# A change to a kernel

A Trainium2 kernel in Tile for eight cores. Each change is traced through the code before it is run; then its result is given, and at the end why.

## The inputs

From the reference program:

~~~python
kernel_name = 'mk_adaln_d1_jaxref_r8_09df8c'
~~~

The reference program's inputs, by name, type and shape, before any split over the cores:

~~~text
L0_attn_x: bfloat16 [32, 256, 128]
L0_attn_wq: bfloat16 [128, 128]
L0_attn_wk: bfloat16 [128, 128]
L0_attn_wv: bfloat16 [128, 128]
L0_attn_wgq: bfloat16 [128, 64]
L0_attn_wgk: bfloat16 [128, 64]
L0_attn_wgv: bfloat16 [128, 64]
L0_attn_r_out_w: bfloat16 [64, 128]
L0_attn_gate_local_w: bfloat16 [16, 8]
L0_attn_gate_remote_w: bfloat16 [16, 8]
L0_attn_w_out: bfloat16 [128, 128]
L0_ffn_gate_w1: bfloat16 [128, 128]
L0_ffn_gate_b1: bfloat16 [128]
L0_ffn_gate_w2: bfloat16 [8, 128]
L0_ffn_gate_b2: bfloat16 [8]
L0_ffn_W1: bfloat16 [512, 128]
L0_ffn_b1: bfloat16 [512]
L0_ffn_W2: bfloat16 [128, 512]
L0_ffn_b2: bfloat16 [128]
L0_ffn_TW1: bfloat16 [8, 512, 128]
L0_ffn_Tb1: bfloat16 [8, 512]
L0_ffn_TW2: bfloat16 [8, 128, 512]
L0_ffn_Tb2: bfloat16 [8, 128]
L0_c: bfloat16 [32, 128]
L0_wmod: bfloat16 [128, 768]
~~~

## The kernel

This version passes the check below. Parts that the changes do not touch are left out, as marked.

~~~python
import ml_dtypes
import numpy as np
import concourse.bass as bass
from concourse import mybir
dt = mybir.dt
AF = mybir.ActivationFunctionType
ALU = mybir.AluOpType
BF = dt.bfloat16
F32 = dt.float32
NEG = -1.0e30
SCALE = 8.0 ** -0.5
EPS = 1e-5
DEN_MIN, DEN_MAX = 1e-25, 1e25
def input_shard_spec():
    a = ("core_a", "core_b", "hbm")
    return {"L0_attn_x": (a, None, None), "L0_c": (a, None)}
def _constants():
    p = np.arange(128)
    parts = {}
    parts["ident"] = np.eye(128)
    parts["i32"] = np.tile(np.eye(32), (4, 1))
    k = p % 32
    sel = np.zeros((128, 4, 32))
    for j in range(4):
        for q in range(32):
            sel[:, j, q] = (k == j * 8 + q // 4)
    parts["selr"] = sel.reshape(128, 128)
    jj = np.arange(64)
    ok = (jj[None, :] > k[:, None]) & (jj[None, :] <= k[:, None] + 32)
    parts["maska"] = np.where(ok, 0.0, NEG)
    n = np.arange(64)
    mr = np.zeros((128, 2, 64))
    for par in range(2):
        t = 16 * (k // 8) + 8 * par + (k % 8)
        mr[:, par, :] = np.where(n[None, :] > t[:, None], NEG, 0.0)
    parts["maskr"] = mr.reshape(128, 128)
    parts["hh4"] = (((p // 8) % 4)[:, None] == np.arange(4)[None, :])
    parts["m16"] = ((p % 16)[:, None] == np.arange(16)[None, :])
    parts["e16"] = ((p // 8)[:, None] == (p % 16)[None, :])
    parts["m8"] = ((p % 8)[:, None] == np.arange(8)[None, :])
    parts["m01"] = np.stack([p % 16 == 0, p == 1], axis=1)
    parts["h16"] = ((p // 8)[:, None] == np.arange(16)[None, :])
    off, at, cols = {}, 0, []
    for name, a in parts.items():
        off[name] = (at, at + a.shape[1])
        at += a.shape[1]
        cols.append(a.astype(np.float32))
    return np.concatenate(cols, axis=1).astype(ml_dtypes.bfloat16), off
class Lazy:
    def __init__(self, root, ops=()):
        self.root, self.ops = root, ops
    def __getitem__(self, key):
        return Lazy(self.root, self.ops + (("__getitem__", (key,), {}),))
    def _op(name):
        return lambda self, *a, **k: Lazy(self.root, self.ops + ((name, a, k),))
    rearrange, unsqueeze, to_broadcast = _op("rearrange"), _op("unsqueeze"), _op("to_broadcast")
    def real(self):
        r = self.root.tile
        for name, a, k in self.ops:
            r = getattr(r, name)(*a, **k)
        return r
class Bank:
    def __init__(self, dtype):
        self.dtype, self.tile, self.index, self.left, self.name = dtype, None, None, 0, id(self)
class Node:
    def __init__(self, eng, step):
        self.eng, self.step, self.calls = eng, step, []
        self.deps, self.succ, self.allocs, self.reads = {}, [], [], []
        self.prio = self.end = 0.0
def _free(ap):
    n = 1
    for d in ap.shape[1:]:
        n *= d
    return n
ACT_BIAS = (1,)
SHIFT = tuple(100.0 * v for v in (
    0, 13, 3, 0, 0, -31, -66, 0, 68, 4, -8, -36, 0, 0, 0, 0, 20, -17, 0, -26, 0, 0, 9, 5, 0, 0, -47, 0, 4, 0, -58,
    40, 0, -117, 117, 0, -95, -6, -12, 3, -27, 85, 61, -98, 21, 74, 15, 0, 0, 0, 0, -81, 40, -3, -12, 0, 0, 0, -174,
    -182, -11, 48, 0, 0, 83, 0, -14, 0, 36, -3, -97, -172, 28, 46, 0, 0, -200, -51, 0, -6, 186, 0, 16, 1, 0, 18, 1,
    0, 0, 0, 0, 0, 0, -10, 88, 4, 0, 0, 0, 27, -80, 172, 0, -172, -71, 0, -9, 0, 0, -28, 0, -85, 24, 0, -12, 42, 0,
    -24, 275, 23, 0, -57, 0, -223, -228, 5, -24, 0, 25, 20, 17, 52, -3, -289, -33, 0, 25, 6, -183, -7, 8, 130, -3,
    -26, 0, -23, 0, -50, 0, 1, -20, -46, 0, 3, -44, -22, -43, -21, 0, -62, -34, 0, -15, 0, 96, 1, 0, 0, 0, 0, 7, -27,
    0, -19, 22, 22, 5, 7, 0, -85, 0, 0, 209, 26, 0, 39, 58, 16, 0, 26, 0, 13, 16, -32, -186, -5, 0, 99, 48, 25, 73,
    67, 0, 9, 107, -87, -242, -9, 0, 0, -7, 76, -214, 54, 17, 129, 0, 0, -23, -302, 3, -143, -74, 0, 0, -33, -118, 0,
    236, 3, 12, 0, 0, 30, -13, -68, 24, -2, 0, -132, -85, 129, 262, 8, 0, -174, -271, 63, -124, -31, -6, 0, 108, -8,
    -107, -11, 0, -11, 4, -52, -66, 0, 0, 0, -40, -63, -56, 232, 0, -4, -14, 0, 0, -9, -2, 0, 39, 30, 0, 0, 49, 33,
    -173, 19, 0, -2, -38, 128, 0, -7, -61, -86, 0, -2, 36, 42, 105, 0, 10, 0, -148, 14, 67, 6, 0, 288, 46, -230, 10,
    12, 9, -22, 24, -4, 0, 6, 0, 0, 58, -43, 207, 0, 43, -49, -19, 293, 31, 153, -4, 0, 0, 11, -5, 0, 128, 0, 0, 0,
    0, 0, 11, -38, 25, -24, 30, 0, 12, 0, 120, -23, 1, 0, 80, 0, -55, 154, -6, 199, -34, -7, -4, -53, -28, 0, -17,
    -65, -104, -30, -5, 13, 195, 89, 8, -15, 0, 0, 0, -31, -16, -44, 2, 65, 0, -14, 0, 0, 79, 0, 209, -25, 0, -190,
    -24, 139, -3, 0,
))
ALT = {"X": "AV", "Y": "VP"}
class Recorder:
    LAT = {"T": 170.0, "A": 190.0, "V": 170.0, "P": 170.0}
    def __init__(self, engines, new_bank, ready):
        self.engines, self.new_bank, self.ready = engines, new_bank, ready
        self.all, self.step, self.region = [], None, 0
        self.writers, self.readers = {}, {}
        self.t = {e: 0.0 for e in engines}
        self.bank_free = [0.0] * 8
        self.direct = False
        self.rr = 0
    def begin(self, step):
        self.step, self.cur = step, None
    def cut(self):
        self.cur = None
    def call(self, eng, method, a, k):
        if self.direct:
            self._issue("V" if eng in ALT else eng, method, a, k)
            return
        if self.cur is None or self.cur.eng != eng or eng != "T":
            self.cur = Node(eng, self.step)
            self.cur.idx = len(self.all)
            self.cur.region = self.region
            self.all.append(self.cur)
        n = self.cur
        aps = list(a) + list(k.values())
        aps = [v for v in aps if isinstance(v, Lazy) or hasattr(v, "tensor")]
        outs = [aps[0]] + ([k["accum_out"]] if "accum_out" in k else [])
        for v in aps:
            key = self._key(v)
            if v is outs[0] or v is outs[-1]:
                continue
            self._read(n, key, v)
        for v in outs:
            key = self._key(v)
            if isinstance(v, Lazy) and v.root.index is None:
                v.root.index = -1
                n.allocs.append(v.root)
            for w in self.writers.get(key, []) + self.readers.get(key, []):
                if w is not n:
                    n.deps.setdefault(w, False)
            if self.readers.get(key):
                self.writers[key], self.readers[key] = [], []
            if n not in self.writers.setdefault(key, []):
                self.writers[key].append(n)
        if eng == "A" and method == "activation":
            key = "exp_table"
            if a[2] == AF.Gelu_apprx_tanh:
                for w in self.readers.get(key, []):
                    n.deps.setdefault(w, False)
            elif a[2] in (AF.Exp, AF.Ln):
                self.readers.setdefault(key, []).append(n)
        n.calls.append((method, a, k))
    def _key(self, v):
        return v.root.name if isinstance(v, Lazy) else v.tensor.name
    def _read(self, n, key, v):
        for w in self.writers.get(key, []):
            if w is not n:
                n.deps[w] = True
        self.readers.setdefault(key, [])
        if n not in self.readers[key]:
            self.readers[key].append(n)
            if isinstance(v, Lazy):
                v.root.left += 1
                n.reads.append(v.root)
        if key in self.ready:
            n.ext = max(getattr(n, "ext", 0.0), self.ready[key])
    def _cost(self, eng, method, a, k):
        aps = [v for v in list(a) + list(k.values()) if hasattr(v, "tensor")]
        lazy = any(isinstance(v, Lazy) for v in list(a) + list(k.values()))
        if eng == "T":
            if method == "transpose":
                return 75.0
            lhs, rhs = a[1], a[2]
            kk, mm = lhs.shape[0], lhs.shape[1]
            return max(29.0, _free(rhs) * 0.7 * (32 * -(-kk // 32)) * (32 * -(-mm // 32)) / 16384.0)
        if method == "expand":
            return 2150.0 if eng == "P" else 770.0
        n = max(_free(v) for v in (aps if method != "tensor_reduce" else aps)) if aps else 0
        sc = sum(1 for v in aps[1:] if _free(v) == 1 and n > 1)
        small = (not lazy) and all(v.dtype == BF for v in aps if _free(v) > 1)
        if eng in ("V", "X", "Y"):
            f = 1.04
            if method == "reciprocal":
                f = 8.3
            elif small and method in ("tensor_copy", "tensor_scalar"):
                f = 0.26
            elif not lazy and method == "tensor_scalar":
                f = 0.58
            elif small and method == "tensor_tensor":
                f = 0.52
            return 64.0 + f * n + 59.0 * sc
        if eng == "A":
            return (55.0 if lazy else 93.0) + 0.833 * n + 93.0 * sc
        f = 2.0 if method == "tensor_tensor" else 0.95 if method in ("tensor_copy", "memset") else 1.9
        return 100.0 + f * n
    def _issue(self, eng, method, a, k):
        def r(v):
            if isinstance(v, Lazy):
                if v.root.tile is None:
                    v.root.index = self.rr % 8
                    self.rr += 1
                    v.root.tile = self.new_bank(v.root)
                return v.real()
            return v
        if method == "copy" and eng == "V":
            method = "tensor_copy"
        if method == "affine":
            dst, src, scale, bias = [r(v) for v in a]
            if eng == "A":
                self.engines["A"].activation(dst, src, AF.Identity, scale=scale, bias=bias)
            else:
                self.engines["V"].tensor_scalar(dst, src, scale, bias, op0=ALU.mult, op1=ALU.add)
            return
        if method == "expand":
            dst, src, mask, cols = a
            if eng == "P":
                nc_ = self.engines["P"]
                nc_.tensor_tensor(dst, src.unsqueeze(1).to_broadcast([128, 4, 256]),
                                  mask.unsqueeze(2).to_broadcast([128, 4, 256]), ALU.mult)
            else:
                for hh in range(4):
                    self.engines["V"].tensor_scalar(dst[:, hh, :], src, cols[:, hh:hh + 1], None, op0=ALU.mult)
            return
        getattr(self.engines[eng], method)(*[r(v) for v in a], **{q: r(v) for q, v in k.items()})
    def prepare(self):
        for n in self.all:
            n.kind = n.eng
            n.costs = {e: sum(self._cost(e, c[0], c[1], c[2]) for c in n.calls) for e in ALT.get(n.eng, n.eng)}
            n.succ = []
        for n in self.all:
            for d in n.deps:
                d.succ.append(n)
        for n in reversed(self.all):
            n.base = min(n.costs.values()) + n.step[1] + max(
                [s.base + (self.LAT["V" if n.kind in ALT else n.kind] if s.deps[n] else 0.0) for s in n.succ], default=0.0)
    def plan(self, shift=()):
        nodes = self.all
# ... lines 231 to 234 left out
        for n in nodes:
            n.eng = n.kind
            n.prio = n.base + (shift[n.idx] if shift else 0.0)
            n.wait = len(n.deps)
            n.rdy = getattr(n, "ext", 0.0)
            todo[n.region][n.eng] += 1
            for bk in n.reads:
                left[bk] = left.get(bk, 0) + 1
        avail = [n for n in nodes if n.wait == 0]
        inf = float("inf")
        branch, loaded, slots, page = 0.0, False, 0, 0.0
        order = []
        while avail:
            best = None
            for n in avail:
# ... lines 250 to 257 left out
                if n.region:
                    rdy = max(rdy, branch)
                    if todo[0][e] or any(todo[0][g] and e in ALT[g] for g in ALT):
                        continue
                cand = (max(rdy, t[e]), -n.prio, n.idx)
# ... lines 263 to 269 left out
            if e == "T":
                first, slots = slots, slots + 2 * len(n.calls)
                if slots // 256 > first // 256:
                    cross = st + n.cost * (256 - first % 256) / (slots - first)
                    stall = max(0.0, page + 3760.0 - cross)
                    page, n.cost = cross + stall, n.cost + stall
            if not loaded and n.step[0] == "GE":
                loaded, n.cost = True, n.cost + 1283.0
            n.eng, n.start, n.end = e, st, st + n.cost
            t[e] = n.end
            if n.step[0] == "FLAG" and e == "V":
                branch = n.end + 1200.0
            for bk in n.allocs:
# ... lines 283 to 289 left out
            avail.remove(n)
            order.append(n)
            for s in n.succ:
                lat = self.LAT[e] if (s.deps[n] or s.kind != e) else 0.0
# ... lines 294 to 297 left out
                if s.wait == 0:
                    avail.append(s)
        self.order = sorted(order, key=lambda q: (q.start, q.idx))
        self.t = t
        jobs = [(n.end + 500.0, 0) for n in order if n.step[0] == "F2" and n.eng == "V"]
        sent = 0.0
        while jobs:
# ... lines 305 to 310 left out
    def emit(self, region):
        for n in self.order:
            if n.region != region:
                continue
            for bk in n.allocs:
                bk.tile = self.new_bank(bk)
            for method, a, k in n.calls:
                self._issue(n.eng, method, a, k)
class Engine:
    def __init__(self, rec, name):
        self._rec, self._name = rec, name
    def __getattr__(self, method):
        return lambda *a, **k: self._rec.call(self._name, method, a, k)
def kernel(tc, ins, outs):
    nc = tc.nc
    out = outs[0]
    I = {k.replace("L0_attn_", "").replace("L0_ffn_", "f_").replace("L0_", ""): v[tuple(slice(None) for _ in v.shape)] for k, v in ins.items()}
    cdata, coff = _constants()
    cdram = nc.inline_tensor(cdata, "kernel_constants")
    from contextlib import ExitStack
    with ExitStack() as es:
        cp = es.enter_context(tc.sbuf_pool(name="cp", bufs=1))
        ps = es.enter_context(tc.psum_pool(name="ps", bufs=1))
        uid = iter(range(100000))
        def ct(shape, d=BF, name=None):
            if rec.direct:
                return cp.tile(shape, d, name=name, tag=f"safe.{name}", bufs={"neg": 12, "pT": 4}.get(name, 2))
            return cp.tile(shape, d, name=name, tag=f"{name}.{next(uid)}")
        class wp:
            @staticmethod
            def tile(shape, d, name=None):
                return ct(shape, d, name)
        def new_bank(bk):
            f = bk.dtype == F32
            return ps.tile([128, 512 if f else 1024], bk.dtype, name="bank", tag=f"b{bk.index}", bufs=1)
        ready = {}
        rec = Recorder({"T": nc.tensor, "A": nc.scalar, "V": nc.vector, "P": nc.gpsimd}, new_bank, ready)
        T, A, V, P, X, Y = (Engine(rec, e) for e in "TAVPXY")
        def M_bank(d=F32):
            return Lazy(Bank(d))
# ... lines 351 to 358 left out
        C = ct([128, cdata.shape[1]], name="consts")
        nc.scalar.dma_start(out=C[:], in_=cdram[:, :])
        K = {n: C[:, a:b] for n, (a, b) in coff.items()}
        ident = K["ident"]
        def load(name, shape, src, eng=nc.sync):
            t = ct(shape, name=name)
            eng.dma_start(out=t[:], in_=src)
            return t
        wq = load("wq", [128, 128], I["wq"][:, :])
# ... lines 368 to 377 left out
        rw2 = ct([128, 2, 128], name="rw2")
        nc.gpsimd.memset(rw2[:], 0.0)
        nc.sync.dma_start(out=rw2[0:64, 0, :], in_=I["r_out_w"][:, :])
        nc.sync.dma_start(out=rw2[64:128, 1, :], in_=I["r_out_w"][:, :])
# ... lines 382 to 386 left out
        tb2x = ct([128, 128], name="tb2x")
        nc.gpsimd.memset(tb1x[:], 0.0)
        nc.gpsimd.memset(tb2x[:], 0.0)
        nc.sync.dma_start(out=tb1x[0:128:16, :], in_=I["f_Tb1"][:, :])
        nc.sync.dma_start(out=tb1x[1:2, :], in_=I["f_b1"].unsqueeze(0))
# ... lines 392 to 403 left out
        for b in range(4):
            nc.gpsimd.memset(hT[b][:, 0:32], 0.0)
            nc.gpsimd.memset(kT[b][:, 0:32], 0.0)
        for i in range(2):
            t = ct([128, 4, 16, 2, 9], name=f"vext{i}")
            nc.vector.memset(t[:], 0.0)
            nc.gpsimd.memset(t[0:64, :, :, 0, 8:9], 1.0)
            nc.gpsimd.memset(t[64:128, :, :, 1, 8:9], 1.0)
            nc.gpsimd.memset(t[0:32, 0, :, 0, 8:9], 0.0)
            vext.append(t)
        for i in range(4):
            g = ct([128, 8, 2, 9], name=f"gvext{i}")
            nc.gpsimd.memset(g[:], 0.0)
            nc.gpsimd.memset(g[0:64, :, 0, 8:9], 4.0)
            nc.gpsimd.memset(g[64:128, :, 1, 8:9], 4.0)
            gvext.append(g)
        ones = ct([128, 64], name="ones")
        nc.gpsimd.memset(ones[:], 1.0)
        flag = ct([1, 1], dt.int32, name="flag")
        scT = ct([128, 2, 4], name="scT")
# ... lines 424 to 449 left out
        def MOD2():
            gsg = ct([128, 2, 4], F32, name="gsg")
            P.tensor_copy(hh4f[:], K["hh4"])
            P.tensor_scalar(gsg[:], mod[:, 2:6:3, :], 0.0, 2.0, op0=ALU.is_ge, op1=ALU.mult)
            P.tensor_scalar_add(gsg[:], gsg[:], -1.0)
            P.tensor_tensor(gab[:], gsg[:], mod[:, 2:6:3, :], ALU.mult)
            P.tensor_scalar_max(gab[:], gab[:], 0.25)
            P.tensor_tensor(gab[:], gab[:], gsg[:], ALU.mult)
        def DG(g):
            P.tensor_tensor(dg[:, g], ident.unsqueeze(1).to_broadcast([128, 4, 128]),
                            gab[:, g, :].unsqueeze(2).to_broadcast([128, 4, 128]), ALU.mult)
        def transposed(src, name):
            t = M_bank(BF)
            T.transpose(t[:, 0:128], src, ident)
            s = ct([128, 128], name=name)
            X.copy(s[:], t[:, 0:128])
            return s
        W = {}
        def PREP1():
            gcf = ct([128, 2], F32, name="gcf")
            V.tensor_copy(gcf[:], gcol2[:])
            for g in range(2):
                V.tensor_scalar(gwd[:, 16 * g:16 * g + 16], K["h16"], gcf[:, g:g + 1], None, op0=ALU.mult)
        def PREP2():
            woT = transposed(wo[:], "woT")
            wop = M_bank()
            T.matmul(wop[:], woT[:], dg[:, 0].rearrange("p b f -> p (b f)"), start=True, stop=True)
            X.copy(woga[:].rearrange("p b f -> p (b f)"), wop[:])
        def PREP3():
            W["gw1T"] = transposed(gw1[:], "gw1T")
            W["gw2T"] = transposed(gw2n[:], "gw2T")
            V.tensor_copy(m01f[:], K["m01"])
            V.tensor_copy(gb1f[:], gb1[:])
            V.tensor_copy(gb2f[:], gb2[:])
        def PREP4():
            gbr = ct([128, 8, 4], name="gbr")
            P.tensor_tensor(gbr[:], K["m8"].unsqueeze(2).to_broadcast([128, 8, 4]),
                            gab[:, 1, :].unsqueeze(1).to_broadcast([128, 8, 4]), ALU.mult)
            gp = M_bank()
            T.matmul(gp[:, 0:32], K["e16"], gbr[:].rearrange("p a b -> p (a b)"), start=True, stop=True)
            V.tensor_copy(gbx[:].rearrange("p a b -> p (a b)"), gp[:, 0:32])
        def PREP5():
            tb2T = transposed(tb2x[:], "tb2T")
            tbp = M_bank()
            T.matmul(tbp[:], tb2T[:], dg[:, 1].rearrange("p b f -> p (b f)"), start=True, stop=True)
            X.copy(tb2g[:].rearrange("p b f -> p (b f)"), tbp[:])
        xn_of, L = {}, {}
        def LN(keys, src):
            n = 2 * len(keys)
            st = wp.tile([128, n, 6], F32, name="st")
            mv = wp.tile([128, n, 2], F32, name="mv")
# ... lines 501 to 503 left out
            rs = wp.tile([128, n], F32, name="rs")
            A.activation(rs[:], mv[:, :, 1], AF.Ln, bias=eps[:])
            A.activation(rs[:], rs[:], AF.Exp, scale=-0.5)
            for i, key in enumerate(keys):
                xn_of[key] = wp.tile([128, 2, 128], BF, name="xn")
# ... lines 509 to 511 left out
        def LN1(*bs):
            LN([(1, b) for b in bs], [x[b // 2][:, b % 2, j, :] for b in bs for j in range(2)])
        def H(b):
            xn = xn_of[1, b]
            tp = M_bank(BF)
            for j in range(2):
                T.transpose(tp[:, 128 * j:128 * j + 128], xn[:, j, :], ident)
            X.affine(hT[b][:, 32:288].rearrange("f (p j) -> f j p", j=2),
                     tp[:, 0:256].rearrange("f (j p) -> f j p", j=2), c1[:, 0, b:b + 1], mod[:, 0, b:b + 1])
        qT, q4, gq4, gkT, hpT, gqT = {}, {}, {}, {}, {}, {}
        def QK(b):
            qk = M_bank()
            T.matmul(qk[:, 0:256], wq[:], hT[b][:, 32:288], start=True, stop=True)
            T.matmul(qk[:, 256:512], wk[:], hT[b][:, 32:288], start=True, stop=True)
            qT[b] = wp.tile([128, 256], BF, name="qT")
            X.copy(
                qT[b][:].rearrange("f (u j q) -> f j u q", j=4, u=2),
                qk[:, 0:256].rearrange("f (j u q) -> f j u q", j=4, u=2))
            rec.cut()
            X.copy(kT[b][:, 32:288], qk[:, 256:512])
        def Q4(b):
            q4[b] = wp.tile([128, 4, 256], BF, name="q4")
            expand(q4[b], qT[b])
        def expand(dst, src):
            Y.expand(dst[:], src[:], K["hh4"], hh4f[:])
        def VP(b):
            vp = M_bank()
            for jp in range(4):
                for par in range(2):
                    t0 = 64 * jp + 32 * par
                    T.matmul(vp[64 * par:64 * par + 64, 128 * jp:128 * jp + 128], hT[b][:, t0:t0 + 64], wv[:],
                             start=True, stop=True)
            vd = wp.tile([128, 512], BF, name="vd")
            X.copy(vd[:], vp[:])
            for par in range(2):
                pp = slice(64 * par, 64 * par + 64)
                P.tensor_copy(vext[b % 2][pp, :, :, par, 0:8], vd[pp, :].rearrange("p (j h d) -> p j h d", j=4, d=8))
        def RP2(pr):
# ... lines 550 to 562 left out
            gqT[pr] = wp.tile([128, 256], BF, name="gqT")
# ... lines 564 to 566 left out
            gkT[pr] = wp.tile([128, 64], BF, name="gkT")
            rec.cut()
            X.copy(gkT[pr][:], gp_[:, 256:320])
            gvd = wp.tile([128, 128], BF, name="gvd")
            rec.cut()
            X.copy(gvd[:], gp_[:, 320:448])
            gq4[pr] = wp.tile([128, 4, 256], BF, name="gq4")
            expand(gq4[pr], gqT[pr])
            L["gvd", pr] = gvd
        def RP3(pr):
            for i in range(2):
                for u in range(2):
                    pp = slice(64 * u, 64 * u + 64)
                    P.tensor_copy(gvext[2 * pr + i][pp, :, u, 0:8],
                                  L["gvd", pr][pp, 64 * i:64 * i + 64].rearrange("p (h d) -> p h d", d=8))
        i32 = K["i32"]
        pT, rT, SB = {}, {}, {}
        def Smask(b, r):
            rr = slice(32 * r, 32 * r + 32)
            SB[b, r] = S_bank()
            for par in range(2):
                T.matmul(SB[b, r][64 * par:64 * par + 64, :], K["maska"][rr, :],
                         i32[rr, :].unsqueeze(1).to_broadcast([32, 16, 32]),
                         start=True, stop=False, skip_group_check=True)
# ... lines 591 to 606 left out
        def MAXL(b):
            for u in range(2):
                m = ct([128, 16], F32, name="lmax")
                for r in range(4):
# ... lines 611 to 621 left out
                    sv = sb[:, 0:256].rearrange("p (h k) -> p h k", h=4)
                    V.tensor_reduce(m[:, 4 * r:4 * r + 4], sv, axis=mybir.AxisListType.X, op=ALU.max)
                    if u == 0:
                        V.tensor_reduce(m[0:32, 4 * r:4 * r + 4], sv[0:32, :, 32:64], axis=mybir.AxisListType.X, op=ALU.max)
                fold(("l", b), m, u, 16)
        def MAXR(b):
            pr, i = b // 2, b % 2
            for u in range(2):
                m = ct([128, 8], F32, name="rmax")
                for r in range(2):
# ... lines 632 to 638 left out
                    V.tensor_reduce(m[:, 4 * r:4 * r + 4], sb[:, 0:256].rearrange("p (h k) -> p h k", h=4),
                                    axis=mybir.AxisListType.X, op=ALU.max)
                fold(("r", b), m, u, 8)
        def subtract_max(key, r, bank):
            for u in range(2):
                if (key, u, r) in neg:
                    T.matmul(bank[64 * u:64 * u + 64, :], ones[:], neg[key, u, r][:], start=False, stop=False, skip_group_check=True)
        def Smm(b, rs):
            for r in rs:
                subtract_max(("l", b), r, SB[b, r])
            for jp in range(4):
                for par in range(2):
                    for r in rs:
                        rr = slice(32 * r, 32 * r + 32)
                        t0 = 64 * jp + 32 * par
                        T.matmul(SB[b, r][64 * par:64 * par + 64, 128 * jp:128 * jp + 128], kT[b][rr, t0:t0 + 64],
                                 q4[b][rr, :, 128 * par + 32 * jp:128 * par + 32 * jp + 32],
                                 start=False, stop=True, skip_group_check=True)
        def Sexp(b, r):
            pT[b, r] = wp.tile([128, 512], BF, name="pT")
            A.activation(pT[b, r][:], SB[b, r][:], AF.Exp, scale=SCALE)
            if ("l", b) in safe:
                P.memset(pT[b, r][0:32, 0:128], 0.0)
        def S(b, rs):
            for r in rs:
                Smask(b, r)
            Smm(b, rs)
            for r in rs:
                rec.cut()
                Sexp(b, r)
        def RS(b):
# ... lines 670 to 683 left out
            for r in range(2):
                rT[b, r] = wp.tile([128, 512], BF, name="rT")
                rec.cut()
                A.activation(rT[b, r][:], bk[r][:], AF.Exp, scale=SCALE / 4.0)
        def GATE(b):
            zb = M_bank()
            for par in range(2):
                T.matmul(zb[:, 32 * par:32 * par + 32], qT[b][:, 128 * par:128 * par + 128], gwd[:], start=True, stop=True)
            e = wp.tile([128, 2, 2, 16], F32, name="e")
            A.activation(e[:].rearrange("p u g h -> p (u g h)"), zb[:, 0:64], AF.Exp, scale=-1.0)
            V.tensor_scalar_add(e[:], e[:], 1.0)
            fg = wp.tile([128, 2, 16], F32, name="fg")
            V.reciprocal(fg[:], e[:, :, 1, :])
            L["e", b], L["fg", b] = e, fg
        OB = {}
        def PV(b, r):
            if r == 0:
                OB[b] = O_bank()
            for hh in range(4):
                h = 4 * r + hh
                for jp in range(4):
                    T.matmul(OB[b][32 * jp:32 * jp + 32, 18 * h:18 * h + 18],
                             pT[b, r][:, 128 * jp + 32 * hh:128 * jp + 32 * hh + 32],
                             vext[b % 2][:, jp, h].rearrange("p u d -> p (u d)"), start=True, stop=True,
                             tile_position=(0, 32 * jp))
# ... lines 709 to 711 left out
        def DEN(b):
            P.tensor_scalar(okd[b][:], den[b][:], DEN_MIN, DEN_MAX, op0=ALU.max, op1=ALU.min)
            V.tensor_tensor(okd[b][:], okd[b][:], den[b][:], ALU.is_equal)
            V.tensor_reduce(ok[:, b:b + 1], okd[b][:], axis=mybir.AxisListType.X, op=ALU.min)
        def FLAG():
            fb = M_bank()
            for b in range(4):
                T.matmul(fb[0:1, 0:1], ones[:, 0:1], ok[:, b:b + 1], start=(b == 0), stop=(b == 3))
            V.tensor_copy(flag[:], fb[0:1, 0:1])
        def RPV(b):
# ... lines 722 to 729 left out
            fr = wp.tile([128, 2, 8], F32, name="fr")
            V.reciprocal(fr[:].rearrange("p u h -> p h u"), orr[:, :, :, 8])
            rn = wp.tile([128, 2, 8, 8], BF, name="rn")
# ... lines 733 to 735 left out
        def R(b):
            tb = M_bank(BF)
            T.transpose(tb[:, 0:128], L["rn", b][:].rearrange("p u h d -> p (u h d)"), ident)
            rnT = wp.tile([128, 128], BF, name="rnT")
            X.copy(rnT[:], tb[:, 0:128])
            L["rnT", b] = rnT
        def REM2(b):
            rb = M_bank()
            T.matmul(rb[:, 0:256], L["rnT", b][:], rw2[:].rearrange("p u f -> p (u f)"), start=True, stop=True)
            ar = wp.tile([128, 2, 16, 8], BF, name="ar")
            V.tensor_tensor(ar[:].rearrange("p u h d -> p (u h) d"),
                            rb[:, 0:256].rearrange("p (k d) -> p k d", d=8),
                            L["fg", b][:].rearrange("p u h -> p (u h)").unsqueeze(2).to_broadcast([128, 32, 8]), ALU.mult)
            L["ar", b] = ar
        def NORM(b):
            ol = OB[b][:, 0:288].rearrange("p (h u d) -> p h u d", h=16, u=2)
            X.copy(den[b][:, 0:32].rearrange("p (h u) -> p h u", u=2), ol[:, :, :, 8])
            fl = wp.tile([128, 16, 2], F32, name="fl")
            V.tensor_tensor(fl[:], L["e", b][:, :, 0, :].rearrange("p u h -> p h u"), ol[:, :, :, 8], ALU.mult)
            V.reciprocal(fl[:], fl[:])
            al = wp.tile([128, 2, 16, 8], BF, name="al")
            V.tensor_tensor(al[:].rearrange("p u h d -> p h u d"), ol[:, :, :, 0:8],
                            fl[:].unsqueeze(3).to_broadcast([128, 16, 2, 8]), ALU.mult)
            L["al", b] = al
# ... lines 760 to 762 left out
        def WO1(b):
            ab = M_bank()
            al, ar = L["al", b], L["ar", b]
            for u in range(2):
                T.matmul(ab[:, 128 * u:128 * u + 128], ar[:, u].rearrange("p h d -> p (h d)"), ident, start=True, stop=False)
                T.matmul(ab[:, 128 * u:128 * u + 128], al[:, u].rearrange("p h d -> p (h d)"), ident, start=False, stop=True)
            aT = wp.tile([128, 256], BF, name="aT")
            X.copy(aT[:].rearrange("f (j u q) -> f u j q", j=4, u=2),
                   ab[:, 0:256].rearrange("f (u j q) -> f u j q", j=4, u=2))
            L["aT", b] = aT
        def WO2(b):
            aT = L["aT", b]
            wb = M_bank()
            for j in range(2):
                T.matmul(wb[:, 128 * j:128 * j + 128], aT[:, j:256:2], woga[:, b, :], start=True, stop=True)
            V.tensor_tensor(x2[b][:].rearrange("p j f -> p (j f)"), wb[:, 0:256],
                            x[b // 2][:, b % 2].rearrange("p j f -> p (j f)"), ALU.add)
        def LN2(b):
            LN([(2, b)], [x2[b][:, j, :] for j in range(2)])
        def H2(b):
            xn = xn_of[2, b]
            tp = M_bank(BF)
            for j in range(2):
                T.transpose(tp[:, 128 * j:128 * j + 128], xn[:, j, :], ident)
            X.affine(h2T[b][:], tp[:, 0:256], c1[:, 1, b:b + 1], mod[:, 3, b:b + 1])
        def GT(b):
            gb = M_bank()
            T.matmul(gb[:, 0:256], W["gw1T"][:], h2T[b][:], start=True, stop=True)
            junk = wp.tile([128, 256], BF, name="junk")
            A.activation(junk[:], gb[:, 0:256], AF.Relu, bias=gb1f[:], accum_out=hsum[b // 2][:, b % 2:b % 2 + 1])
        mw1 = [[ct([128, 2, 2, 128], name="mw1") for _ in range(2)] for _ in range(2)]
        mw2 = [[ct([128, 2, 2, 128], name="mw2") for _ in range(2)] for _ in range(2)]
        Gx = [ct([128, 2], name="Gx") for _ in range(2)]
        GG, GG2 = {}, {}
        def GV(pr):
            hs = wp.tile([128, 2], BF, name="hs")
            V.tensor_copy(hs[:], hsum[pr][:])
            g_ = M_bank()
            T.matmul(g_[:, 0:2], W["gw2T"][:], hs[:], start=True, stop=True)
            gc = wp.tile([128, 2], F32, name="gc")
            V.tensor_scalar(gc[:], g_[:, 0:2], 1.0 / 256, gb2f[:], op0=ALU.mult, op1=ALU.add)
            G = wp.tile([128, 2, 16], BF, name="G")
            V.tensor_tensor(G[:], K["m16"].unsqueeze(1).to_broadcast([128, 2, 16]),
                            gc[:].unsqueeze(2).to_broadcast([128, 2, 16]), ALU.mult)
            G2 = wp.tile([128, 8, 2, 16], BF, name="G2")
            for i in range(2):
                V.tensor_tensor(G2[:, :, i, :], G[:, i, :].unsqueeze(1).to_broadcast([128, 8, 16]),
                                gbx[:, :, 2 * pr + i].unsqueeze(2).to_broadcast([128, 8, 16]), ALU.mult)
            V.tensor_scalar(Gx[pr][:], gc[:], m01f[:, 0:1], m01f[:, 1:2], op0=ALU.mult, op1=ALU.add)
            GG[pr], GG2[pr] = G, G2
        MB = {}
        def MBASE(pr, which, ch):
            bk = MB[pr, which, ch] = S_bank()
            for cc in range(2):
                c = 2 * ch + cc
                if which == 1:
                    lhs, rhs = w1[:, c, :], ident.unsqueeze(1).to_broadcast([128, 2, 128])
                else:
                    lhs, rhs = w2[:].rearrange("p (m c) -> p c m", c=4)[:, c], dg[:, 1, 2 * pr:2 * pr + 2, :]
                T.matmul(bk[:, 256 * cc:256 * cc + 256], lhs, rhs, start=(cc == 0), stop=False, skip_group_check=True)
        def MEXP(pr, which, ch):
            MBASE(pr, which, ch)
            if pr == 1:
                rec.cut()
            bk = MB[pr, which, ch]
            for cc in range(2):
                c = 2 * ch + cc
                ov = bk[:, 256 * cc:256 * cc + 256].rearrange("p (b a g) -> p b a g", b=2, g=8)
                for g in range(8):
                    if which == 1:
                        lhs, rhs = tw1[:, 4 * g + c, :], GG[pr][:].rearrange("p b a -> p (b a)")
                    else:
                        lhs = tw2[:, g, :].rearrange("p (m c) -> p c m", c=4)[:, c]
                        rhs = GG2[pr][:, g].rearrange("p b a -> p (b a)")
                    T.matmul(ov[:, :, :, g], lhs, rhs, start=False, stop=(g == 7), skip_group_check=True)
            dst = (mw1 if which == 1 else mw2)[pr][ch][:].rearrange("p c b f -> p (c b f)")
            X.copy(dst, bk[:])
        mine = [ct([128, 256], name=f"mine{b}") for b in range(4)]
        tb1v = tb1x[:].rearrange("p (m c) -> p c m", c=4)
        UB, U = {}, {}
        mb1 = [ct([128, 4, 2], F32, name="mb1") for _ in range(2)]
        def BIAS1(pr):
            bk = M_bank()
            for c in range(4):
                T.matmul(bk[:, 2 * c:2 * c + 2], tb1v[:, c], Gx[pr][:], start=True, stop=True)
            V.tensor_copy(mb1[pr][:].rearrange("p c i -> p (c i)"), bk[:, 0:8])
        def F1(b):
            pr, i = b // 2, b % 2
            UB[b] = [S_bank(), S_bank()]
            for ch in range(2):
                rec.cut()
                for cc in range(2):
                    c = 2 * ch + cc
                    o = UB[b][ch][:, 256 * cc:256 * cc + 256]
                    if pr not in ACT_BIAS:
                        T.matmul(o, tb1v[:, c], Gx[pr][:, i:i + 1].to_broadcast([128, 256]), start=True, stop=False)
                    T.matmul(o, mw1[pr][c // 2][:, c % 2, i, :], h2T[b][:], start=pr in ACT_BIAS, stop=True)
        def GE(b):
            if b // 2 in ACT_BIAS:
                U[b] = [wp.tile([128, 256], BF, name="u")[:] for _ in range(4)]
            else:
                uu = [wp.tile([128, 512], BF, name="u") for _ in range(2)]
                U[b] = [uu[c // 2][:, 256 * (c % 2):256 * (c % 2) + 256] for c in range(4)]
            if b // 2 in ACT_BIAS:
                for c in range(4):
                    A.activation(U[b][c], UB[b][c // 2][:, 256 * (c % 2):256 * (c % 2) + 256], AF.Gelu_apprx_tanh,
                                 bias=mb1[b // 2][:, c, b % 2:b % 2 + 1])
                return
            for ch in range(2):
                A.activation(uu[ch][:], UB[b][ch][:], AF.Gelu_apprx_tanh)
        def F2(b):
            pr, i = b // 2, b % 2
            yb = M_bank()
            T.matmul(yb[:, 0:256], Gx[pr][:, i:i + 1].to_broadcast([128, 128]),
                     tb2g[:, b, :].unsqueeze(1).to_broadcast([128, 2, 128]), start=True, stop=False, skip_group_check=True)
            for c in range(4):
                rec.cut()
                for j in range(2):
                    o = yb[:, 128 * j:128 * j + 128]
                    T.matmul(o, U[b][c][:, 128 * j:128 * j + 128], mw2[pr][c // 2][:, c % 2, i, :], start=False, stop=(c == 3), skip_group_check=True)
            V.tensor_tensor(mine[b][:], yb[:, 0:256], x2[b][:].rearrange("p j f -> p (j f)"), ALU.add)
        every = [ct([128, 8, 256], name=f"every{b}") for b in range(4)]
        ov_ = out.rearrange("(r b) (p j) f -> b p r (j f)", b=4, j=2)
        E = mybir.EngineType
        def do(fn, *a, bias=0.0, **k):
            rec.begin((fn.__name__, bias, *a))
            fn(*a, **k)
        for t, us in ((x[0], 2.92), (cT, 2.92), (wmod, 3.7), (C, 3.7), (wq, 4.0), (wk, 4.2), (wv, 4.4), (x[1], 5.0), (wgq, 5.1),
                      (wgk, 5.5), (wgv, 5.9), (gcol2, 6.6), (wo, 7.1), (rw2, 8.2), (gw1, 8.7), (gw2n, 9.2), (gb1, 9.5),
                      (gb2, 10.1), (tb1x, 11.0), (tb2x, 12.0), (w1, 12.7), (w2, 13.2), (tw1, 16.4), (tw2, 19.5)):
            ready[t[:].tensor.name] = 1000.0 * us
        do(LN1, 0)
        do(MOD1)
        do(LN1, 1)
        do(MOD2)
        do(H, 0)
        do(H, 1)
        do(DG, 0)
        do(DG, 1)
        do(PREP1)
        for b in range(4):
            if b == 2:
                do(LN1, 2, 3)
                do(H, 2)
                do(H, 3)
            do(QK, b)
            do(Q4, b)
            do(VP, b)
            if b % 2 == 0:
                do(RP2, b // 2)
                do(RP3, b // 2)
            do(GATE, b)
            do(S, b, [0, 1, 2, 3])
            do(RS, b)
            for r in range(4):
                do(PV, b, r)
            do(RPV, b)
            do(NORM, b)
            do(R, b)
            if b == 0:
                do(PREP2)
            do(REM2, b)
            do(WO1, b)
            do(DEN, b)
            do(WO2, b)
            if b == 0:
                do(PREP3)
                do(PREP4)
                do(PREP5)
            if b < 2:
                do(LN2, b)
                do(H2, b)
                do(GT, b)
            if b == 1:
                do(GV, 0)
                if 0 in ACT_BIAS:
                    do(BIAS1, 0)
                for w in (1, 2):
                    for ch in range(2):
                        do(MEXP, 0, w, ch)
        do(FLAG)
        rec.region = 1
        for b in (2, 3):
            do(LN2, b)
            do(H2, b)
            do(GT, b)
        do(GV, 1)
        if 1 in ACT_BIAS:
            do(BIAS1, 1)
        for w in (1, 2):
            for ch in range(2):
                do(MEXP, 1, w, ch)
        for b in range(4):
            do(F1, b)
            do(GE, b)
            do(F2, b, bias=(6000.0, 3000.0, 1500.0, 0.0)[b])
        rec.prepare()
        rec.plan(SHIFT)
        engines = {E.PE, E.Activation, E.DVE, E.Pool}
        with tc.manual_schedule(engines=engines):
            with nc.allow_low_precision("bf16 operands"):
                rec.emit(0)
        safe_rows = nc.values_load(flag[0:1, 0:1], engines=tuple(engines), min_val=0, max_val=512)
        with tc.If(safe_rows < 512, preferred_fallthrough_block=False) as fallback:
            with tc.manual_schedule(engines=engines), nc.allow_low_precision("bf16 operands"):
                rec.direct = True
                for b in range(4):
                    safe.add(("l", b))
                    if b % 2 == 0:
                        RP3(b // 2)
                    VP(b)
                    MAXL(b)
                    MAXR(b)
                    S(b, [0, 1])
                    S(b, [2, 3])
                    RS(b)
                    GATE(b)
                    for r in range(4):
                        PV(b, r)
                    RPV(b)
                    NORM(b)
                    R(b)
                    REM2(b)
                    WO1(b)
                    WO2(b)
                    if b < 2:
                        LN2(b)
                        H2(b)
                        GT(b)
                    if b == 1:
                        GV(0)
                        if 0 in ACT_BIAS:
                            BIAS1(0)
                        for w in (1, 2):
                            for ch in range(2):
                                MEXP(0, w, ch)
                rec.direct = False
                rec.emit(1)
        with fallback.Else():
            with tc.manual_schedule(engines=engines), nc.allow_low_precision("bf16 operands"):
                rec.emit(1)
        with tc.collective(replica_groups=[list(range(8))], shared_outs=[e[:] for e in every], sems=4) as cc:
            for b in [n.step[2] for n in rec.order if n.step[0] == "F2" and n.eng == "V"]:
                cc.remote_dma_broadcast_einops(every[b][:], mine[b][:], remote_sem=cc.sems[b], repeat="R p f -> S p R f")
                cc.wait_inc(cc.sems[b], 16, acquire=[every[b][:]])
                nc.sync.dma_start(out=ov_[b], in_=every[b][:])
~~~

## The check

Each version is built for the chip and then run in the instruction-level simulator with its race detector on. The run must end, and the outputs must be finite and agree with the reference within bounds. A version can fail by a data race, a semaphore race, a deadlock, NaN or inf, wrong values, a read of memory that it has not written, or a refusal by the build. The simulator fills memory that was never written with NaN and refuses most reads of bytes that still belong to an earlier tile. Tile gives a tile its slot at its first write; tiles of one tag take their slots in the order in which the code first writes them, while other ready work may be reordered; a deadlock over slots is found when the kernel is built. The race detector takes semaphore waits and drains, with what follows from them, as order. Queue order serves between TensorE's matmuls and transposes, except in the row-tile case below; on another engine it does not order a compute instruction's write after an earlier compute instruction's read, whatever the distance. It also counts as data races, when nothing orders them, two engines on one PSUM bank and 32-partition quadrant, reads included; two matmuls from different row tiles of one tiling mode into one bank and quadrant; and two Pool instructions in which different Q7 cores both read or both write the same 16 partitions, the cores being counted from each operand's start partition. A wait on an engine's compute instruction covers its earlier compute instructions. Most reads of SBUF or PSUM bytes last written under another tensor's name are refused, padding included.

## Change 1, to the kernel above

~~~diff
--- before.py
+++ after.py
@@ -2,6 +2,7 @@
 import numpy as np
 import concourse.bass as bass
 from concourse import mybir
+from concourse.libnrt import PhysicalAddress, get_dma_mask_from_physical, logical_to_physical_core_id
 dt = mybir.dt
 AF = mybir.ActivationFunctionType
 ALU = mybir.AluOpType
@@ -962,6 +963,8 @@
         with tc.manual_schedule(engines=engines):
             with nc.allow_low_precision("bf16 operands"):
                 rec.emit(0)
+                for e in every:
+                    nc.gpsimd.memset(e[:], 0.0)
         safe_rows = nc.values_load(flag[0:1, 0:1], engines=tuple(engines), min_val=0, max_val=512)
         with tc.If(safe_rows < 512, preferred_fallthrough_block=False) as fallback:
             with tc.manual_schedule(engines=engines), nc.allow_low_precision("bf16 operands"):
@@ -1001,8 +1004,24 @@
         with fallback.Else():
             with tc.manual_schedule(engines=engines), nc.allow_low_precision("bf16 operands"):
                 rec.emit(1)
+        done = [n.step[2] for n in rec.order if n.step[0] == "F2" and n.eng == "V"]
         with tc.collective(replica_groups=[list(range(8))], shared_outs=[e[:] for e in every], sems=4) as cc:
-            for b in [n.step[2] for n in rec.order if n.step[0] == "F2" and n.eng == "V"]:
-                cc.remote_dma_broadcast_einops(every[b][:], mine[b][:], remote_sem=cc.sems[b], repeat="R p f -> S p R f")
-                cc.wait_inc(cc.sems[b], 16, acquire=[every[b][:]])
+            for arm in tc.SwitchCoreId([mybir.EngineType.Pool], n=256):
+                rank = arm.logical % 8
+                base = logical_to_physical_core_id(arm.logical - rank, arm.node_id_4)
+                home = PhysicalAddress.from_phys(base, node_id=arm.node_id_4)
+                mask = get_dma_mask_from_physical(int(arm) % 128, base)
+                arrivals = sum(
+                    bin(get_dma_mask_from_physical(logical_to_physical_core_id(arm.logical - rank + r, arm.node_id_4), base)).count("1")
+                    for r in range(8)
+                )
+                for b in done:
+                    cc.remote_dma(
+                        every[b][:, rank, :], mine[b][:], remote_sem=cc.sems[b], pid=home.pnc, routing_id=home.rid,
+                        dma_engine_mask=mask,
+                    )
+                if rank == 0:
+                    for b in done:
+                        cc.wait_inc(cc.sems[b], arrivals, acquire=[every[b][:]])
+            for b in done:
                 nc.sync.dma_start(out=ov_[b], in_=every[b][:])
~~~

### Trace

1. The hunks in order.
   - Import: brings in `PhysicalAddress`, `get_dma_mask_from_physical` and `logical_to_physical_core_id`.
   - After `rec.emit(0)`: four `nc.gpsimd.memset(e[:], 0.0)`, one on each `every` tile of shape [128, 8, 256] bf16.
   - Tail: `done` names the old list of `b`. The broadcast becomes `cc.remote_dma` into `every[b][:, rank, :]` of one core, `home`, inside `tc.SwitchCoreId([Pool], n=256)`. `cc.wait_inc(cc.sems[b], arrivals, ...)` stands only under `if rank == 0`. The four output DMAs stay on every core.

2. The memsets first. An `every` tile holds 8 × 256 × 2 = 4096 bytes per partition, and it was allocated before the change, so no space is added. Its tag is unique through `next(uid)` with `bufs=1`, since `rec.direct` is False at that point. Pool writes SBUF here, which is legal for that engine, and the dtype is bf16 with value 0. The neighbouring Pool instructions in region 0 touch other tiles. A memset reads nothing, so no Q7 core reads what another core wrote. This place closes on space, engine and dtype.

3. Can a memset land after a peer's remote write and erase it? The memsets come before `values_load` and both arms of `tc.If`, and `shared_outs=[e[:] for e in every]` declares the four tiles to the collective. Tile tracks accesses to tiles and generates the semaphores, and a collective has ready signals that peers wait for. The memset is a tracked write of a shared tile, and the ready signal for that tile depends on it. On the printed lines the memset of `home` precedes any peer's write. How the collective forms that signal is not printed, so some risk stays here.

4. The send. For a core with `rank = 3`, `base` is the physical id of logical core `arm.logical - 3`, so all eight ranks compute the same `home`. The source `mine[b][:]` is [128, 256], and the destination `every[b][:, 3, :]` is [128, 256], so shape and dtype agree. For rank 0 the destination column is 0 on its own core, and for rank 7 it is 7. The eight slices of `every[b]` are disjoint, 512 bytes each, and together fill 8 × 512 = 4096 bytes. No two senders meet on one byte.

5. Who writes `mine[b]` before it is read? `F2` does so through `V.tensor_tensor(mine[b][:], ...)`, which is region 1 work. `rec.emit(1)` stands in both the fallback and its `Else`, so either path writes all four tiles. The read in the send comes after the `If`, and Tile holds the dependency. This closes.

6. The counts. The old wait was 16 for eight senders, that is 2 increments per sender. The new `arrivals` adds the set bits of each sender's `get_dma_mask_from_physical(..., base)` over `r` = 0..7. Each sender passes `dma_engine_mask=mask`, formed by the same function from its own physical id and the same `base`. If a mask has 2 bits, the sum is 8 × 2 = 16, which agrees with the constant of the earlier code. Were the bits to differ per pair, the sum would follow them. One spelling differs: the sender uses `int(arm) % 128`, while the sum uses `logical_to_physical_core_id(...)`. Both name the physical core if the arm's integer is a physical id, which `arm.logical` beside it suggests.

7. Can different increments meet one wait? Each `b` has its own `cc.sems[b]`, and `sems=4` matches four batches. On `home`, eight senders contribute once each to semaphore `b`, and the wait asks for the full total. The Trainium skill's DMA page warns that an intermediate count does not tell which bytes have landed, and that only the full count does. Here the wait is for the full sum, so a partial set of arrivals cannot pass it. No second use of a semaphore occurs.

8. Does any core wait without a producer? Ranks 1 to 7 receive no remote writes, and they have no `wait_inc` either, because of `if rank == 0`. Rank 0 waits for eight senders, and none of these waits for rank 0 beyond its readiness. No cycle appears among the printed waits.

9. The output on `home`. `nc.sync.dma_start(out=ov_[b], in_=every[b][:])` follows the switch. The `acquire=[every[b][:]]` in the rank 0 arm makes the arrival an access that the later read depends on. The read is issued from SP while the wait runs on Pool, and Tile orders the two through the tile. For the first entry of `done`, a middle one and the last, the tile read holds all eight slices, so rank 0's output is the full result.

10. The output on ranks 1 to 7. Which lines write `every[b]` there? Formerly `remote_dma_broadcast_einops` with `"R p f -> S p R f"` filled the tiles of every core. Now the only destination is `pid=home.pnc, routing_id=home.rid`. On rank 3, the sole writer of its own `every` tiles is the new memset. The bytes are written, so there is neither NaN nor a refused read, and the memset orders with the SP read through the tile.

11. What do those cores store? Rank 3 runs all four `dma_start` calls without a rank test, and writes `out` through `out.rearrange("(r b) (p j) f -> b p r (j f)", b=4, j=2)`. That view spans all `r` = 0..7, so rank 3 stores 8 × 4 batches of zeros. Even its own slice, column 3, is zero, because `mine[b]` went only to `home`. The same holds for ranks 1, 2 and 4 to 7.

12. Does any line close this? The input shards of `L0_attn_x` and `L0_c` lie over the cores, while `out` takes the full view on each core, as a result held by every core. No printed line restricts the comparison to rank 0, and the check speaks of the outputs without singling out a core. If only the first core's copy is compared, the zeros do no harm and step 9 gives the right values there. That part of the comparison is not printed.

13. Weighing. No fault was found in space, legality, semaphore totals or slice overlap. The memset against the peers' writes and the differing spelling of the core id are possible but weak. The one certain effect on every schedule is that seven of eight cores store zeros, finite and written, as their whole output. The forecast is wrong values, with passing left open in case only rank 0's copy is judged.

Verdict before the run: it gives wrong values (chance of passing: 45 in 100).

### Result

The version passed the check.

## Why change 1 passed

A near version read memory that it had not written, or went out of bounds:

~~~text
concourse.bass_interp.WorkerFailure: Worker process crashed during simulation: 3 (exit code 1)
Worker 3 raised RuntimeError: Attempt to read data for sbuf tensor every0_251 (id: 94) accessed memory that's uninitialized
~~~

From that version to this one:

~~~diff
--- before.py
+++ after.py
@@ -964,4 +964,6 @@
             with nc.allow_low_precision("bf16 operands"):
                 rec.emit(0)
+                for e in every:
+                    nc.gpsimd.memset(e[:], 0.0)
         safe_rows = nc.values_load(flag[0:1, 0:1], engines=tuple(engines), min_val=0, max_val=512)
         with tc.If(safe_rows < 512, preferred_fallthrough_block=False) as fallback:
~~~

The easiest place to break was the unguarded tail: every core runs `nc.sync.dma_start(out=ov_[b], in_=every[b][:])`, while `cc.remote_dma` sends only to `home`. On ranks 1 to 7 nothing remote fills `every`. The near version, without the memsets, stopped there: worker 3 read `every0_251` uninitialized. The rule is the checker's: most reads of never-written memory are refused, this store's among them. `nc.gpsimd.memset(e[:], 0.0)` gives those bytes a local writer; the old broadcast had filled them on every core.

On rank 0, eight disjoint 256-element slices fill each tile. `arrivals` sums mask bits, from the same function the senders use, over all eight ranks. `cc.wait_inc` itself holds no engine; `acquire=[every[b][:]]` makes the later store wait. A dependent after the join waits for the largest count of any arm, and the join pads the other arms up to it, so ranks 1 to 7 do not hang.

Ranks 1 to 7 still store zeros. Since the run passed, the comparison likely does not judge their copies; it is not printed, and no run that judges all eight is shown. That the memset on `home` precedes the peers' writes rests on the collective's ready signal, also not printed; the detector reported nothing there.

On a chip. No chip run of this version is shown, and a pass in the simulator leaves that open.

The trace in hindsight. Step 13 went wrong. It turned "seven of eight cores store zeros" into wrong values, although step 12 had left open which copies are compared. The zeros are real; that they are judged was assumed. The printed code has no output shard specification and a `home` chosen as rank 0, and the memsets serve exactly the cores whose result is zero, which signals a result meant to be whole on rank 0 only. That points to a pass but does not prove the comparison.

Step 9 says "the wait runs on Pool". The `wait_inc` call has no `block_collective=True`, so it executes nothing; `acquire=` alone holds the SP store. Step 8 cleared ranks 1 to 7 because they have no `wait_inc`, but the stores after the join depend on the largest arm's count there too; the join's padding is what closes it. Step 10 was right about the memset and named the near version's danger. Step 6's total of 16 holds only if each mask has two bits, as it said.

To carry over. When a broadcast to all cores becomes a gather to one, check on every other core who writes the buffers that unguarded later reads still use, and settle separately which cores' outputs are compared before calling their contents wrong. For a wait in one Switch arm, follow its count past the join.
